# A change to a kernel

A Trainium2 kernel in raw Bass. Each change is traced through the code before it is run; then its result is given, and at the end why.

## The inputs

The reference program's inputs, by name, type and shape:

~~~text
L0_attn_x: float32 [4, 512, 128]
L0_attn_ln_g: float32 [128]
L0_attn_ln_b: float32 [128]
L0_attn_mh_g: float32 [8, 64]
L0_attn_mh_b: float32 [8, 64]
L0_attn_W_up_l: float32 [256, 128]
L0_attn_b_up_l: float32 [256]
L0_attn_W_up_r: float32 [512, 128]
L0_attn_b_up_r: float32 [512]
L0_attn_W_down: float32 [128, 512]
L0_attn_b_down: float32 [128]
L0_attn_conv_w: float32 [4]
L0_attn_conv_b: float32 []
L0_attn_W_skip: float32 [512, 256]
L0_attn_b_skip: float32 [512]
L0_attn_W_i: float32 [8, 256]
L0_attn_b_i: float32 [8]
L0_attn_W_f: float32 [8, 256]
L0_attn_b_f: float32 [8]
L0_attn_W_o: float32 [512, 256]
L0_attn_b_o: float32 [512]
L0_attn_W_q: float32 [512, 256]
L0_attn_b_q: float32 [512]
L0_attn_W_k: float32 [512, 256]
L0_attn_b_k: float32 [512]
L0_attn_W_v: float32 [512, 256]
L0_attn_b_v: float32 [512]
L0_ffn_w_router: float32 [128, 8]
L0_ffn_w1: float32 [8, 128, 512]
L0_ffn_b1: float32 [8, 512]
L0_ffn_w2: float32 [8, 512, 128]
L0_ffn_b2: float32 [8, 128]
~~~

## The kernel

This version passes the check below. Parts that the changes do not touch are left out, as marked.

~~~python
# ... lines 1 to 3 stand in the diff
F32 = mybir.dt.float32
F32R = mybir.dt.float32r
BF16 = mybir.dt.bfloat16
I32 = mybir.dt.int32
U32 = mybir.dt.uint32
ALU = mybir.AluOpType
ACT = mybir.ActivationFunctionType
AX_X = mybir.AxisListType.X
P = 128
D = 128
NT = 16
NB = 4
NC = 4
S = NC * P
NE = 8
F = 512
# ... lines 20 to 24 left out
H = 8
HD = 64
HID = H * HD
NP_ = H // 2
CAP = 15.0
# ... lines 30 to 42 stand in the diff
ROW = {"mhb": 0, "mhg": 512, "bdown": 1024, "cw": 1152, "cb": 1156}
NBROW, NROW = 2048, 1157
class Steps:
    def __init__(self, eng, sem):
        self.eng, self.sem, self.base, self.n = eng, sem, 0, 0
    def did(self, ins):
        ins.then_inc(self.sem, 1)
        self.n += 1
    def do(self, ins):
        self.did(ins)
        self.eng.wait_ge(self.sem, self.base + self.n)
    def settle(self):
        self.eng.wait_ge(self.sem, self.base + self.n)
    def loop(self, i, per):
        self.before = self.base + self.n
        self.base, self.n, self.per = self.before + i * per, 0, per
    def looped(self, count):
        assert self.n == self.per, (self.n, self.per)
        self.base, self.n = self.before + count * self.per, 0
def macaron(nc, x, consts, colpack, rowpack, w_router, w1, w2, b2, wul, wult, wurt, wqt, wkt, wskt, wvt, wot,
# ... lines 63 to 67 left out
    with ExitStack() as ctx:
        def sb(name, shape, dt=F32):
            return ctx.enter_context(nc.sbuf_tensor(name, shape, dt))
        def sem(name):
            return ctx.enter_context(nc.semaphore(name))
        bank = [ctx.enter_context(nc.psum_tensor(f"bank{i}", [P, 512], F32)) for i in range(8)]
        with ExitStack() as first:
            def whole(name, shape):
                return first.enter_context(nc.sbuf_tensor(name, shape, F32))
            W2 = whole("W2", [P, NE, FC, D])
# ... lines 78 to 84 stand in the diff
            XN1 = second.enter_context(nc.sbuf_tensor("XN1", [P, NT, SLOT], F32))
        WQH, WKH, WSKH = (sb(name, [P, 2, HID], F32R) for name in ("WQH", "WKH", "WSKH"))
        XCH = sb("XCH", [P, 2, 512], F32R)
# ... lines 88 to 97 stand in the diff
        B2 = sb("B2", [P, NE, D])
# ... lines 99 to 105 stand in the diff
        HBX = sb("HBX", [P, 2])
# ... lines 107 to 110 left out
        BIAS3 = sb("BIAS3", [65, 4 * HID], BF16)
# ... lines 112 to 118 stand in the diff
        def row(name, w):
# ... lines 120 to 122 left out
        def col(name, i=0, lo=0, hi=P):
            return COLS[lo:hi, COL[name] + i:COL[name] + i + 1]
        ident = const("ident")
# ... lines 126 to 155 left out
        SA = sb("SA", [P, 4, 6])
# ... lines 157 to 176 stand in the diff
        KW = sb("KW", [P, 2, H, HD])
        VX = sb("VX", [P, 2, H, HD + 1])
# ... lines 179 to 187 stand in the diff
        w1r_flat = W1R[:, :, :].rearrange("p i n -> p (i n)")
        H2 = w1r_flat[:, 0:HID].rearrange("p (h d) -> p h d", h=H)
# ... lines 190 to 196 left out
        CREDIT = sb("CREDIT", [1, 10])
        x_loaded = [sem(f"x_loaded_{q}") for q in range(4)]
# ... lines 199 to 204 stand in the diff
        def per_ffn(name):
            return [sem(f"{name}_{f}") for f in range(2)]
        def per_ffn_ring(name, n=RING):
            return [[sem(f"{name}_{f}_{i}") for i in range(n)] for f in range(2)]
# ... lines 209 to 221 left out
        xt_low, xc_high, xc_low = sem("xt_low"), sem("xc_high"), sem("xc_low")
        a_var, a_rstd, z_ready, u_ready = sem("a_var"), sem("a_rstd"), sem("z_ready"), sem("u_ready")
        a_var2, a_rstd2, ubd_ready = sem("a_var2"), sem("a_rstd2"), sem("ubd_ready")
        pj_full, pj_free = sem("pj_full"), [sem(f"pj_free_{i}") for i in range(2)]
        tr_full, tr_free = sem("tr_full"), sem("tr_free")
        tanh_ready, xc_ready, rows_ready = sem("tanh_ready"), sem("xc_ready"), sem("rows_ready")
        rth_ready, m3_ready = sem("rth_ready"), sem("m3_ready")
        dm_full, dm_free, st_full, pt_ready = sem("dm_full"), sem("dm_free"), sem("st_full"), sem("pt_ready")
        hv_full, hv_read, cs_ready, qs_ready = sem("hv_full"), sem("hv_read"), sem("cs_ready"), sem("qs_ready")
        cen_ready, sq_ready, hvar_ready = sem("cen_ready"), sem("sq_ready"), sem("hvar_ready")
        hn_ready, outg_ready = sem("hn_ready"), sem("outg_ready")
        PJ = bank[0:2]
# ... lines 234 to 240 stand in the diff
        NTR = len(TR_USES)
        def pj_bank(use):
            return PJ_USES.index(use) % 2
        def pj_full_at(b, use):
# ... lines 245 to 251 stand in the diff
        def dm_read_at(b, use):
            return dm_free, b * NDM + DM_USES.index(use) + 2
# ... lines 254 to 270 left out
        @block.sync
# ... lines 272 to 278 stand in the diff
            sp.wait_ge(fill_made, 1)
            sp.dma_start(slots[0].rearrange("(k p) w -> p k w", p=P), FILL).then_inc(slots_filled[0], 16)
            sp.dma_start(W1[:, :, :], w1).then_inc(ffn_loaded, 16)
            sp.dma_start(W2[:, :, :, :], w2).then_inc(ffn_loaded, 16)
# ... lines 283 to 311 left out
            for g in range(4):
                sp.wait_ge(ffn_done[1], 4 * g + 4)
                sp.dma_start(out_v[:, 4 * g:4 * g + 4, :], X[:, 4 * g:4 * g + 4, :]).then_inc(out_stored, 16)
            sp.wait_ge(out_stored, 64)
        @block.gpsimd
        def _(pool):
# ... lines 318 to 323 stand in the diff
                lo, hi = GROUPS[f][group]
# ... lines 325 to 327 left out
                step.do(g.tensor_copy(XN[f][:, :, D], const("token")))
            def ffn(f):
                if f == 0:
                    rstd(0, 0)
                rstd(f, 1)
# ... lines 333 to 339 stand in the diff
                pool.wait_ge(slots_filled[f], 16)
# ... lines 341 to 392 left out
        def _(act):
# ... lines 394 to 403 left out
            def ffn(f):
# ... lines 405 to 407 left out
                a.activation(EX[:, :, :], EX[:, :, :], ACT.Exp).then_inc(exp_ready[f], 1)
                if f == 0:
# ... lines 410 to 416 stand in the diff
                def x_block(k, j):
                    act.wait_ge(xbt_full[f], k + 1)
                    a.activation(XBT[:, j % 2, :], bank[j % 2][:, 0:P], ACT.Copy).then_inc(xbt_copied[f], 1)
                def relu(k, j):
                    act.wait_ge(h_full[f], 2 * k + 1)
                    for c in range(2):
                        ins = a.activation(HT[:, j % 2, c, :], bank[2 + j % 2][:, c * P:(c + 1) * P], ACT.Relu,
                                           bias=W1R[:, j % 2, F + c:F + c + 1])
# ... lines 425 to 439 left out
            def head_silu(b):
# ... lines 441 to 448 left out
                a.activation(TH, YH, ACT.Tanh).then_inc(tanh_ready, 1)
            def round_xc(b):
                act.wait_ge(xc_ready, b + 2)
                a.activation(XCH[:, :, :], XC[:, :, :], ACT.Copy).then_inc(xc_high, 1)
# ... lines 453 to 461 stand in the diff
                i = pj_bank(use)
# ... lines 463 to 472 stand in the diff
            def take(b, c, what):
                act.wait_ge(*pj_full_at(b, f"{what}{c}"))
# ... lines 475 to 484 left out
            def decays(b, c, hf):
                n = b * NC + c
                act.wait_ge(pt_ready, 2 * n + 1)
                act.wait_ge(*dm_full_at(b, f"{('even', 'odd')[hf]}{c}"))
                for m in range(4):
                    h = 2 * m + hf
                    ins = a.activation(DT[:, hf, m, :], DM[:, m * P:(m + 1) * P], ACT.Exp, bias=AC[:, c, h:h + 1])
                ins.then_inc(dm_free, 1)
# ... lines 493 to 502 left out
            def out_t(b, c):
                act.wait_ge(*tr_full_at(b, f"o{c}"))
# ... lines 505 to 511 stand in the diff
                    xn_channels(1, 0)
# ... lines 513 to 518 left out
                    xn_channels(1, 1)
# ... lines 520 to 533 stand in the diff
                    head_silu(b + 1)
            def sequence(b, last):
# ... lines 536 to 544 left out
                if not last:
# ... lines 546 to 554 stand in the diff
                for high, weights in ((WVH, WVF), (WOH, WOF), (WURH, WURT)):
                    a.activation(high[:, :], weights[:, :], ACT.Copy).then_inc(w_high, 1)
                for high, weights in ((WQH, WQT), (WKH, WKT), (WSKH, WSKT)):
                    a.activation(high[:, :, :], weights[:, :, :], ACT.Copy).then_inc(w_high, 1)
# ... lines 559 to 562 left out
# ... lines 563 to 574 stand in the diff
            ffn(1)
        @block.tensor
        def _(pe):
            t_ = nc.tensor
            def mm(o, l, r, start=True, stop=True):
                return t_.matmul(o, l, r, start=start, stop=stop, skip_group_check=True)
            def mm3(o, l, r, start=True, stop=True):
                mm(o, l[0], r[0], start, False)
                mm(o, l[0], r[1], False, False)
                return mm(o, l[1], r[0], False, stop)
# ... lines 585 to 600 left out
            def ffn(f):
# ... lines 602 to 612 left out
                if f == 0:
                    pe.wait_ge(attn_loaded, 160)
                    pe.wait_ge(folds_ready, 1)
                    for i, w in enumerate((WVT, WOT)):
                        for j in range(2):
                            ins = mm(bank[4 + 2 * i][:, :], WUL[:, j, :], w[:, j, :], j == 0, j == 1)
                        ins.then_inc(fold_full, 1)
# ... lines 620 to 625 stand in the diff
# ... lines 626 to 662 left out
            def dm_wait(b, use):
                pe.wait_ge(dm_free, b * NDM + DM_USES.index(use) + 1)
                return DM
# ... lines 666 to 674 left out
            def head_x(b):
                pe.wait_ge(xt_low, b + 1)
                for j in range(2):
                    at = slice(j * P, (j + 1) * P)
# ... lines 679 to 691 stand in the diff
                    dst = pj_wait(b, f"{name}{m}")
                    for j in range(2):
                        at = slice(m * P, (m + 1) * P)
                        ins = mm3(dst[:, :], (high[:, j, at], low[:, j, at]), (XCH[:, j, :], XCL[:, j, :]),
                                  j == 0, j == 1)
                    ins.then_inc(pj_full, 1)
# ... lines 698 to 709 stand in the diff
                    ins = t_.transpose(dst[:, m * P:(m + 1) * P], KT[:, m, c * P:(c + 1) * P], ident)
                ins.then_inc(tr_full, 1)
            def project(b, c, what):
                at = slice(c * P, (c + 1) * P)
                i = "vors".index(what)
                if what == "s":
                    parts = [((XCH[:, j, at], XCL[:, j, at]), (WSKH[:, j, :], WSKL[:, j, :])) for j in range(2)]
                else:
                    high, low = {"v": (WVH, WVL), "o": (WOH, WOL), "r": (WURH, WURL)}[what]
                    parts = [((XTH[:, at], XTL[:, at]), (high[:, :], low[:, :]))]
                dst = pj_wait(b, f"{what}{c}")
                mm(dst[:, :], ONES3[:, :], BIAS3[:, i * HID:(i + 1) * HID], True, False)
                for x_, w_ in parts:
                    ins = mm3(dst[:, :], x_, w_, False, x_ is parts[-1][0])
                ins.then_inc(pj_full, 1)
            def decays(b, c, hf):
                dm_wait(b, f"{('even', 'odd')[hf]}{c}")
# ... lines 727 to 740 stand in the diff
                    pe.wait_ge(*pj_read_at(b, "k2"))
                    pe.wait_ge(*pj_read_at(b, "k3"))
                for m in range(4):
                    for hf in range(2):
                        rows = slice(hf * HD, (hf + 1) * HD)
                        ins = mm(SB[hf][:, m * P:(m + 1) * P], KT[rows, m, c * P:(c + 1) * P],
                                 QT[rows, m, c * P:(c + 1) * P])
                        if m == 3:
                            ins.then_inc(st_full, 1)
# ... lines 750 to 783 left out
            def down_out(b, c):
                dst = tr_wait(b, f"d{c}")
                for m in range(4):
                    ins = mm(dst[:, 0:D], OUTT[:, m, :], WDT[:, m, :], m == 0, m == 3)
                ins.then_inc(tr_full, 1)
# ... lines 789 to 799 stand in the diff
# ... lines 800 to 806 left out
                if nxt:
                    project(*nxt, "o")
                if last and c == 3:
# ... lines 810 to 815 stand in the diff
                if nxt:
                    project(*nxt, "r")
# ... lines 818 to 825 left out
                if last and c == 3:
                    for q in range(3):
# ... lines 828 to 833 stand in the diff
                if last:
                    for c in (2, 3):
# ... lines 836 to 860 stand in the diff
            ffn(1)
        @block.vector
        def _(dve):
            v = nc.vector
            step = Steps(dve, dve_step)
            do, did = step.do, step.did
            def bc(ap, shape):
                return ap.unsqueeze(len(ap.shape)).to_broadcast(shape)
# ... lines 869 to 897 left out
            def ffn(f):
# ... lines 899 to 901 left out
# ... lines 902 to 907 stand in the diff
                logits = bank[3][:, 0:NT * NE].rearrange("p (t e) -> p t e", e=NE)
                do(v.tensor_reduce(RT[:, 0, :], logits, AX_X, ALU.max))
                do(v.tensor_tensor(OH[:, :, :], logits, bc(RT[:, 0, :], [P, NT, NE]), ALU.is_equal))
                rev = const("rev").unsqueeze(1).to_broadcast([P, NT, NE])
# ... lines 912 to 919 left out
                do(v.tensor_tensor_scan(INCL[:, :, :].rearrange("p e t -> p (e t)"), const("reset16"),
                                        TOTE[:, :, :].rearrange("p e t -> p (e t)"), 0.0, ALU.mult, ALU.add))
# ... lines 922 to 925 left out
                do(v.tensor_tensor_scan(EB[:, 1, :], const("ones")[:, 0:NE], EB[:, 0, :], 0.0, ALU.mult, ALU.add))
# ... lines 927 to 936 left out
                do(v.tensor_tensor(BE[:, :, :], bc(const("blk"), [P, 24, NE]),
                                   EB[:, 1, :].unsqueeze(1).to_broadcast([P, 24, NE]), ALU.is_ge))
# ... lines 939 to 986 left out
                if f == 0:
# ... lines 988 to 991 left out
# ... lines 992 to 997 stand in the diff
                for j in range(2):
                    ins = v.tensor_copy(BULB[:, j, :], col("bul", j).to_broadcast([P, P]))
# ... lines 1000 to 1011 left out
                did(v.tensor_scalar(WKT[:, :, :], WKT[:, :, :], HD ** -0.5, None, ALU.mult))
# ... lines 1013 to 1019 stand in the diff
                    did(v.tensor_tensor(row(name, HID), bank[5 + 2 * i][:, :], row(name, HID), ALU.add))
# ... lines 1021 to 1025 left out
                did(v.tensor_copy(BIAS3[32:33, :], BMID))
# ... lines 1027 to 1036 stand in the diff
                step.settle()
                v.memset(MIN[:, :], 0.0).then_inc(attn_consts, 1)
# ... lines 1039 to 1061 left out
            def low_weights():
# ... lines 1063 to 1069 left out
                v.memset(CREDIT[:, 0:1], 0.0).then_inc(w_low, 1)
            def low_xt(b):
                dve.wait_ge(*pj_read_at(b, "z"))
                v.tensor_tensor(XTL[:, :], XT[:, :], XTH[:, :].bitcast(F32), ALU.subtract).then_inc(xt_low, 1)
            def low_xc(b):
                dve.wait_ge(xc_high, b + 1)
                v.tensor_tensor(XCL[:, :, :], XC[:, :, :], XCH[:, :, :].bitcast(F32), ALU.subtract).then_inc(xc_low, 1)
            def silu(b):
                dve.wait_ge(tanh_ready, b + 1)
                v.scalar_tensor_tensor(out=XC[:, :, :], in0=TH, scalar=1.0, in1=YH,
                                       op0=ALU.add, op1=ALU.mult).then_inc(xc_ready, 1)
# ... lines 1081 to 1116 stand in the diff
                dve.wait_ge(*tr_full_at(b, f"k{c}"))
                v.tensor_tensor(KW[:, c % 2, :, :], TR[:, :].rearrange("p (h d) -> p h d", h=H),
                                bc(EW[:, c, :], [P, H, HD]), ALU.mult).then_inc(tr_free, 1)
# ... lines 1120 to 1124 left out
            def weigh(b, c, hf):
                n = b * NC + c
                dve.wait_ge(st_full, 2 * n + hf + 1)
                dve.wait_ge(*dm_read_at(b, f"{('even', 'odd')[hf]}{c}"))
                v.tensor_tensor(PT[:, hf, :, :].rearrange("p m t -> p (m t)"), SB[hf][:, :],
                                DT[:, hf, :, :].rearrange("p m t -> p (m t)"), ALU.mult).then_inc(pt_ready, 1)
# ... lines 1131 to 1164 left out
            def variance(b, c):
                dve.wait_ge(sq_ready, b * NC + c + 1)
                do(v.tensor_reduce(HS[:, 1, :], SQ[:, :, :], AX_X, ALU.add))
                v.tensor_scalar(HS[:, 2, :], HS[:, 1, :], 1.0 / HD, 1e-6, ALU.mult, ALU.add).then_inc(hvar_ready, 1)
# ... lines 1169 to 1175 left out
            def update_x(b, c):
                dve.wait_ge(*tr_full_at(b, f"d{c}"))
                t = X[:, bass.ds(b * 4 + c, 1), :].rearrange("p a d -> p (a d)")
# ... lines 1179 to 1186 stand in the diff
                if c:
# ... lines 1188 to 1191 left out
                    second_norm(b + 1)
# ... lines 1193 to 1200 stand in the diff
# ... lines 1201 to 1216 left out
            def sequence(b, last):
                for c in range(NC):
# ... lines 1219 to 1243 stand in the diff
            step.looped(NB - 1)
# ... lines 1245 to 1250 left out
        at, w = CONST[name]
# ... lines 1252 to 1256 left out
    put("mask", np.tile(np.where(p <= c, 0.0, NEG), (1, 4)))
# ... lines 1258 to 1261 left out
    put("rev", np.tile(NE - np.arange(NE), (P, 1)))
    put("thr", np.tile(P * np.arange(NT), (P, 1)))
    put("fill", NT * P + P * np.arange(NBLK)[None, :] + p)
    put("token", P * np.arange(NT)[None, :] + p)
    put("blk", np.tile(np.arange(24), (P, 1)))
    put("reset", np.tile(np.arange(S) % P != 0, (P, 1)))
    put("reset16", np.tile(np.arange(NE * NT) % NT != 0, (P, 1)))
# ... lines 1269 to 1277 left out
    cols = np.zeros((P, NCOL), np.float32)
# ... lines 1279 to 1289 left out
    gates = np.zeros((P, 2, 40), np.float32)
# ... lines 1291 to 1309 left out
~~~

## The check

Each version is built for the chip and then run in the instruction-level simulator with its race detector on. The run must end, and the outputs must be finite and agree with the reference within bounds. A version can fail by a data race, a semaphore race, a deadlock, NaN or inf, wrong values, a read of memory that it has not written, or a refusal by the build. The simulator fills memory that was never written with NaN and refuses most reads of bytes that still belong to an earlier tile.

## Change 1, to the kernel above

~~~diff
--- before.py
+++ after.py
@@ -1,3 +1,4 @@
+import math
 from contextlib import ExitStack
 import concourse.bass as bass
 from concourse import mybir
@@ -30,13 +31,14 @@
 NEG = -1.0e30
 CONST = {}
 _at = 0
-for _n, _w in (("ident", 128), ("tri", 128), ("ones", 128), ("mask", 512), ("sel", 1024), ("decl", 128),
-               ("decr", 4), ("fill", 23), ("token", 16), ("rev", 8), ("thr", 16), ("blk", 24),
-               ("reset", 512), ("reset16", 128)):
+for _n, _w in (("ident", 128), ("tri", 128), ("ones", 128), ("mask", 512), ("fill", 23), ("token", 16), ("rev", 8),
+               ("thr", 16), ("blk", 24), ("reset16", 128), ("sel", 1024), ("decl", 128), ("decr", 4), ("reset", 512)):
     CONST[_n] = (_at, _w)
     _at += _w
 NCONST = _at
-FIRST = CONST["mask"][0]
+FIRST, KEPT = CONST["mask"][0], CONST["sel"][0]
+Q = P // NC
+COPIES = Q // 8
 COL = {"g": 0, "b": 1, "bshift": 2, "bul": 10, "bq": 12, "bk": 16, "bif": 20}
 NCOL = 21
 BROW = {"bv": 0, "bo": 512, "br": 1024, "bsk": 1536}
@@ -78,7 +80,7 @@
             BROWS = whole("BROWS", [P, 4 * HID])
             WQT, WKT, WSKT = (whole(name, [P, 2, HID]) for name in ("WQT", "WKT", "WSKT"))
             WVF, WOF, WURT = (whole(name, [P, HID]) for name in ("WVF", "WOF", "WURT"))
-            WCT, WIFT = whole("WCT", [P, 256]), whole("WIFT", [P, 2, 40])
+            WCT = whole("WCT", [P, 256])
             XT, XC = whole("XT", [P, 512]), whole("XC", [P, 2, 512])
         with ExitStack() as second:
             second.enter_context(nc.sbuf_tensor("BEFORE_XN1", [P, NE * FC * D + 4 * HID], F32))
@@ -88,10 +90,10 @@
         WVH, WOH, WURH, XTH = (sb(name, [P, HID], F32R) for name in ("WVH", "WOH", "WURH", "XTH"))
         WQL, WKL, WSKL = (sb(name, [P, 2, HID], F32R) for name in ("WQL", "WKL", "WSKL"))
         WVL, WOL, WURL = (sb(name, [P, HID], F32R) for name in ("WVL", "WOL", "WURL"))
-        WCL, WIFL = sb("WCL", [P, 256], F32R), sb("WIFL", [P, 2, 40], F32R)
+        WCL = sb("WCL", [P, 256], F32R)
         XTL, XCL = sb("XTL", [P, 512], F32R), sb("XCL", [P, 2, 512], F32R)
         X = sb("X", [P, NT, D])
-        K = sb("K", [P, NCONST])
+        K = sb("K", [P, KEPT])
         COLS = sb("COLS", [P, NCOL])
         ROWS = sb("ROWS", [P, NROW])
         W1 = sb("W1", [P, NE, W1C])
@@ -99,7 +101,8 @@
         WR = sb("WR", [P, NE])
         WUL = sb("WUL", [P, 2, D])
         WULT = sb("WULT", [P, 3 + 256])
-        WCH, WIFH = sb("WCH", [P, 256], F32R), sb("WIFH", [P, 2, 40], F32R)
+        WCH = sb("WCH", [P, 256], F32R)
+        WIFT, WIF4 = sb("WIFT", [P, 2, 40]), sb("WIF4", [P, 2, 2, Q])
         WVT = sb("WVT", [P, 2, HID])
         WOT = sb("WOT", [P, 2, HID])
         WDT = sb("WDT", [P, FC, D])
@@ -112,7 +115,7 @@
         SK23 = sb("SK23", [P, 2, HID])
         BMID = SK23[0:1, :, :].rearrange("p i n -> p (i n)").bitcast(BF16)
         ONES3 = sb("ONES3", [65, P], BF16)
-        SEL3 = sb("SEL3", [72, H * P], BF16)
+        SELQ = sb("SELQ", [P, NC, H * P], BF16)
         def const(name):
             a, w = CONST[name]
             return K[:, a:a + w]
@@ -157,20 +160,26 @@
         LA = sb("LA", [P, 12, 4])
         YH = XNT[:, 0:2, :]
         TH = XNT[:, 2:4, :]
-        TIF = sb("TIF", [40, 512])
-        F15 = sb("F15", [H, 512])
-        FS = sb("FS", [H, 512])
-        GT = sb("GT", [96, 512])
-        MM = sb("MM", [H, 512])
-        MMID = sb("MMID", [H, 512], BF16)
-        M3 = sb("M3", [72, 512], BF16)
-        MIN = sb("MIN", [H, NC + 1])
-        G3 = sb("G3", [H, NC])
-        G3M = sb("G3M", [H, NC, NP_])
+        TIF = sb("TIF", [P, 2, P])
+        F15 = sb("F15", [P, P])
+        FL = sb("FL", [P, 2, P])
+        AG = sb("AG", [P, 2, P])
+        MM = sb("MM", [P, P])
+        REST = sb("REST", [P, P])
+        MHI, MMID = sb("MHI", [P, P], BF16), sb("MMID", [P, P], BF16)
+        M3 = sb("M3", [P, P], BF16)
+        ENDS, CARRY = sb("ENDS", [P, 2, NC]), sb("CARRY", [P, 2, NC])
+        MIN, MINC = sb("MIN", [P, NC + 1]), sb("MINC", [P, NC])
+        PAIR = sb("PAIR", [P, 2])
+        GM = sb("GM", [P, 2, NC * NP_])
+        IO = sb("IO", [P, 192])
+        WHERE = sb("WHERE", [P, 16])
+        SELR, DECLQ, HEADS = (sb(name, [P, P]) for name in ("SELR", "DECLQ", "HEADS"))
+        CMASK, ROWM, PICK = sb("CMASK", [P, NC]), sb("ROWM", [P, NC * NP_]), sb("PICK", [P, NC, H])
+        NMU, BIF = sb("NMU", [P, 2]), sb("BIF", [P, 2])
         AC = sb("AC", [P, NC, H])
         EW = sb("EW", [P, NC, H])
         DEC = sb("DEC", [P, NC, NP_])
-        MINM = sb("MINM", [H, NC, NP_])
         MINB = sb("MINB", [P, NC, NP_])
         E1 = sb("E1", [P, NP_, P])
         QS = sb("QS", [P, NP_, P])
@@ -179,9 +188,8 @@
         RTH = sb("RTH", [P, HID])
         xn_flat = XN0[:, :, :].rearrange("p t w -> p (t w)")
         OT = xn_flat[:, 0:2 * HID].rearrange("p (i n) -> p i n", i=2)
-        sel_at = CONST["sel"][0]
-        GR = [xn_flat[:, 2 * HID:3 * HID], xn_flat[:, 3 * HID:4 * HID],
-              K[:, sel_at:sel_at + HID], K[:, sel_at + HID:sel_at + 2 * HID]]
+        GR23 = sb("GR23", [P, 2, HID])
+        GR = [xn_flat[:, 2 * HID:3 * HID], xn_flat[:, 3 * HID:4 * HID], GR23[:, 0, :], GR23[:, 1, :]]
         SK = [HT[:, i, :, :].rearrange("p c t -> p (c t)") for i in range(2)] + [SK23[:, i, :] for i in range(2)]
         DT = WVT[:, :, :].rearrange("p i (m t) -> p i m t", t=P)
         PT = WOT[:, :, :].rearrange("p i (m t) -> p i m t", t=P)
@@ -199,6 +207,8 @@
         first_loaded, consts_loaded, cols_loaded = sem("first_loaded"), sem("consts_loaded"), sem("cols_loaded")
         ffn_loaded, attn_loaded = sem("ffn_loaded"), sem("attn_loaded")
         cleared, constants_cast = sem("cleared"), sem("constants_cast")
+        counted, picks_ready = sem("counted"), sem("picks_ready")
+        bif_scaled, bif_full, carry_ready = sem("bif_scaled"), sem("bif_full"), sem("carry_ready")
         fill_made, out_stored = sem("fill_made"), sem("out_stored")
         slots_filled = [sem(f"slots_filled_{f}") for f in range(2)]
         dve_step, pool_step = sem("dve_step"), sem("pool_step")
@@ -234,7 +244,7 @@
         TR, DM = bank[2], bank[3]
         SB = bank[4:6]
         NB_ = bank[6:8]
-        PJ_USES = ["z", "x0", "x1", "v0", "o0", "r0", "gates", "q0", "q1", "q2", "q3", "k0", "k1", "k2", "k3", "s0",
+        PJ_USES = ["z", "x0", "x1", "v0", "o0", "gates", "r0", "q0", "q1", "q2", "q3", "k0", "k1", "k2", "k3", "s0",
                    *(f"{what}{c}" for c in range(1, NC) for what in "vors")]
         NPJ = len(PJ_USES)
         TR_USES = ["k0", "k1", "u0", "k2", "u1", "o0", "d0", "k3", "u2", "o1", "d1", "o2", "d2", "o3", "d3"]
@@ -245,7 +255,7 @@
             return pj_full, b * NPJ + PJ_USES.index(use) + 1
         def pj_read_at(b, use):
             return pj_free[pj_bank(use)], b * (NPJ // 2) + PJ_USES.index(use) // 2 + 2
-        DM_USES = ["columns", *(f"{what}{c}" for c in range(NC) for what in ("even", "odd", "state"))]
+        DM_USES = ["carry", "columns", *(f"{what}{c}" for c in range(NC) for what in ("even", "odd", "state"))]
         NDM = len(DM_USES)
         def dm_full_at(b, use):
             return dm_full, b * NDM + DM_USES.index(use) + 1
@@ -272,7 +282,7 @@
         def _(sp):
             for q in range(4):
                 sp.dma_start(X[:, 4 * q:4 * q + 4, :], x_v[:, 4 * q:4 * q + 4, :]).then_inc(x_loaded[q], 16)
-            sp.dma_start(K[:, FIRST:], consts[:, FIRST:]).then_inc(consts_loaded, 16)
+            sp.dma_start(K[:, FIRST:], consts[:, FIRST:KEPT]).then_inc(consts_loaded, 16)
             sp.dma_start(COLS[:, :], colpack).then_inc(cols_loaded, 16)
             sp.dma_start(BROWS[:, :], rowpack[0:NBROW].partition_broadcast(P)).then_inc(cols_loaded, 16)
             sp.dma_start(ROWS[:, :], rowpack[NBROW:NBROW + NROW].partition_broadcast(P)).then_inc(cols_loaded, 16)
@@ -318,6 +328,17 @@
             g = nc.gpsimd
             step = Steps(pool, pool_step)
             step.did(g.memset(MHALF[:, :], -0.5))
+            def count(at, pattern, base, per_partition):
+                n = math.prod(num for _, num in pattern)
+                return g.iota(IO[:, at:at + n], pattern, base=base, channel_multiplier=per_partition,
+                              allow_small_or_imprecise_dtypes=True)
+            step.did(count(0, [[0, 1]], 0, 1))
+            step.did(count(1, [[-Q, 3]], -Q, 1))
+            step.did(count(4, [[8, 3]], 8, 0))
+            step.did(count(8, [[2, 4]], 0, 0))
+            step.did(count(16, [[0, 4], [1, Q]], 0, 0))
+            step.settle()
+            count(144, [[1, NC], [0, H]], 0, 0).then_inc(counted, 1)
             step.did(g.memset(FILL, 0.0))
             step.settle()
             def rstd(f, group):
@@ -333,7 +354,7 @@
                 if f == 0:
                     pool.wait_ge(consts_loaded, 16)
                     g.tensor_copy(FILL[:, :, D], const("fill")).then_inc(fill_made, 1)
-                    for buffer, value in ((ONES3[:, :], 1.0), (M3[:, :], 0.0), (GT[:, :], 0.0), (VX[:, :, :, :], 1.0)):
+                    for buffer, value in ((ONES3[:, :], 1.0), (VX[:, :, :, :], 1.0)):
                         g.memset(buffer, value)
                     g.memset(BIAS3[:, :].bitcast(U32), 0).then_inc(cleared, 1)
                 token_numbers(f)
@@ -410,7 +431,10 @@
                     act.wait_ge(consts_loaded, 16)
                     a.activation(IDB[:, :], ident, ACT.Copy)
                     a.activation(MASKB[:, :], const("mask"), ACT.Copy)
-                    a.activation(SEL3[:, :], const("sel")[0:72, :], ACT.Copy).then_inc(constants_cast, 1)
+                    act.wait_ge(picks_ready, 1)
+                    a.activation(SELQ[:, :, :].rearrange("p c (h s) -> p (c h) s", h=H),
+                                 PICK[:, :, :].rearrange("p c h -> p (c h)").unsqueeze(2).to_broadcast([P, NC * H, P]),
+                                 ACT.Copy).then_inc(constants_cast, 1)
                     for i, dst in enumerate((WVF, WOF)):
                         act.wait_ge(fold_full, 2 * i + 1)
                         a.activation(dst[:, :], bank[4 + 2 * i][:, :], ACT.Copy).then_inc(fold_copied, 1)
@@ -453,9 +477,9 @@
             def head_gates(b):
                 act.wait_ge(*pj_full_at(b, "gates"))
                 i = pj_bank("gates")
-                a.activation(TIF[0:H, :], PJ[i][0:H, :], ACT.Tanh, scale=1.0 / CAP, bias=col("bif", 0, 0, H))
-                a.activation(TIF[32:32 + H, :], PJ[i][32:32 + H, :], ACT.Tanh, scale=1.0 / CAP,
-                             bias=col("bif", 0, 32, 32 + H)).then_inc(pj_free[i], 1)
+                a.activation(TIF[:, 1, :], PJ[i][:, P:2 * P], ACT.Tanh, scale=1.0 / CAP, bias=BIF[:, 1:2])
+                a.activation(TIF[:, 0, :], PJ[i][:, 0:P], ACT.Tanh, scale=1.0 / CAP, bias=BIF[:, 0:1])\
+                 .then_inc(pj_free[i], 1)
             def head_qk(b, m):
                 use = f"q{m}" if m < 4 else f"k{m - 4}"
                 act.wait_ge(*pj_full_at(b, use))
@@ -463,10 +487,10 @@
                 a.activation(QKT[:, m, :], PJ[i][:, :], ACT.Identity, bias=col("bq", m)).then_inc(pj_free[i], 1)
             def head_columns(b):
                 act.wait_ge(*dm_full_at(b, "columns"))
-                cols = DM[:, 0:NC * 96].rearrange("p (c r) -> p c r", c=NC)
-                per_chunk = DM[:, 384:384 + 2 * NC * NP_].rearrange("p (i c m) -> p i c m", i=2, c=NC)
-                a.activation(AC[:, :, :], cols[:, :, 0:H], ACT.Copy)
-                a.activation(EW[:, :, :], cols[:, :, 64:64 + H], ACT.Exp)
+                cols = DM[:, 0:2 * P].rearrange("p (i c r) -> p i c r", i=2, c=NC)
+                per_chunk = DM[:, 2 * P:2 * P + 2 * NC * NP_].rearrange("p (i c m) -> p i c m", i=2, c=NC)
+                a.activation(AC[:, :, :], cols[:, 0, :, 0:H], ACT.Copy)
+                a.activation(EW[:, :, :], cols[:, 1, :, 0:H], ACT.Exp)
                 a.activation(MINB[:, :, :], per_chunk[:, 1], ACT.Copy)
                 a.activation(DEC[:, :, :], per_chunk[:, 0], ACT.Exp).then_inc(dm_free, 1)
                 act.wait_ge(*dm_read_at(b, "columns"))
@@ -505,7 +529,8 @@
                 a.activation(OUTT[:, :, :].rearrange("p m t -> p (m t)"), TR[:, :], ACT.Copy).then_inc(tr_free, 1)
             def chunk(b, c, last):
                 nxt = (b, c + 1) if c < NC - 1 else None if last else (b + 1, 0)
-                decays(b, c, 0)
+                if c:
+                    decays(b, c, 0)
                 if c >= 2:
                     out_t(b, c - 2)
                 if last and c == 3:
@@ -520,14 +545,14 @@
                 if nxt:
                     take(*nxt, "o")
                 state_decays(b, c)
+                if c == NC - 1 and not last:
+                    round_xc(b + 1)
+                    head_gates(b + 1)
                 if nxt:
                     take(*nxt, "r")
                 if c < NC - 1:
                     take(*nxt, "s")
-                elif not last:
-                    round_xc(b + 1)
-                    head_gates(b + 1)
-                else:
+                elif last:
                     xn_channels(1, 2)
                 if c == 2 and not last:
                     head_in(b + 1)
@@ -546,9 +571,9 @@
                     for m in range(4, 8):
                         head_qk(b + 1, m)
                     take(b + 1, 0, "s")
+                    head_columns(b + 1)
+                    decays(b + 1, 0, 0)
                 out_t(b, 3)
-                if not last:
-                    head_columns(b + 1)
             def split_weights():
                 act.wait_ge(y_full[0], NBLK)
                 act.wait_ge(attn_consts, 1)
@@ -563,12 +588,13 @@
             take(0, 0, "v")
             take(0, 0, "o")
             round_xc(0)
+            head_gates(0)
             take(0, 0, "r")
-            head_gates(0)
             for m in range(8):
                 head_qk(0, m)
             take(0, 0, "s")
             head_columns(0)
+            decays(0, 0, 0)
             with act.Fori(0, NB - 1) as b:
                 sequence(b, False)
             sequence(NB - 1, True)
@@ -620,6 +646,10 @@
                         for j in range(2):
                             ins = mm(bank[5 + 2 * i][:, :], BULB[:, j, :], w[:, j, :], j == 0, j == 1)
                         ins.then_inc(fold_full, 1)
+                    pe.wait_ge(bif_scaled, 1)
+                    for i in range(2):
+                        ins = mm(bank[3][:, P + i:P + i + 1], HEADS[32 * i:32 * i + H, :], col("bif", 0, 32 * i, 32 * i + H))
+                    ins.then_inc(bif_full, 1)
                     pe.wait_ge(fold_copied, 2)
                     pe.wait_ge(attn_consts, 1)
                 pe.wait_ge(ffn_loaded, 48)
@@ -679,13 +709,21 @@
                     mm3(pj_wait(b, f"x{j}")[:, :], (WCH[:, at], WCL[:, at]), (XTH[:, :], XTL[:, :]))\
                         .then_inc(pj_full, 1)
             def head_gates(b):
-                pe.wait_ge(xc_low, b + 1)
+                pe.wait_ge(xc_ready, b + 2)
                 dst = pj_wait(b, "gates")
-                for j in range(2):
-                    ins = mm3(dst[0:40, :], (WIFH[:, j, :], WIFL[:, j, :]), (XCH[:, j, :], XCL[:, j, :]),
-                              j == 0, j == 1)
+                for w in (1, 0):
+                    for j in range(2):
+                        for c in range(NC):
+                            ins = mm(dst[c * Q:(c + 1) * Q, w * P:(w + 1) * P], WIF4[:, j, w, :],
+                                     XC[:, j, c * P:(c + 1) * P], j == 0, j == 1)
                 ins.then_inc(pj_full, 1)
+            def head_carry(b):
+                pe.wait_ge(carry_ready, b + 1)
+                mm(dm_wait(b, "carry")[:, 0:2 * NC], SELR[:, :], ENDS[:, :, :].rearrange("p i c -> p (i c)"))\
+                    .then_inc(dm_full, 1)
             def head_qk(b, high, low, name, between=None):
+                if name == "q":
+                    pe.wait_ge(xc_low, b + 1)
                 for m in range(4):
                     if m == 1 and between:
                         between()
@@ -698,12 +736,10 @@
             def head_columns(b):
                 pe.wait_ge(rows_ready, b + 1)
                 dst = dm_wait(b, "columns")
-                for c in range(NC):
-                    t_.transpose(dst[:, c * 96:(c + 1) * 96], GT[:, c * P:(c + 1) * P], ident[0:96, 0:96])
-                for i, per_chunk in enumerate((G3M, MINM)):
-                    ins = mm(dst[:, 384 + i * NC * NP_:384 + (i + 1) * NC * NP_], const("decl")[0:H, :],
-                             per_chunk[:, :, :].rearrange("p c m -> p (c m)"))
-                ins.then_inc(dm_full, 1)
+                for i in range(2):
+                    t_.transpose(dst[:, i * P:(i + 1) * P], AG[:, i, :], ident)
+                mm(dst[:, 2 * P:2 * P + 2 * NC * NP_], DECLQ[:, :], GM[:, :, :].rearrange("p i n -> p (i n)"))\
+                    .then_inc(dm_full, 1)
             def k_tokens(b, c):
                 dst = tr_wait(b, f"k{c}")
                 for m in range(4):
@@ -727,14 +763,12 @@
                 mm(DM[:, :], IDB[:, :], MASKB[:, :], True, False)
                 for m in range(4):
                     h = 2 * m + hf
-                    ins = mm(DM[:, m * P:(m + 1) * P], SEL3[:, h * P:(h + 1) * P], M3[:, c * P:(c + 1) * P],
-                             False, m == 3)
+                    ins = mm(DM[:, m * P:(m + 1) * P], SELQ[:, c, h * P:(h + 1) * P], M3[:, :], False, m == 3)
                 ins.then_inc(dm_full, 1)
             def state_decays(b, c):
                 dm_wait(b, f"state{c}")
                 for m in range(4):
-                    ins = mm(DM[:, m * P:(m + 1) * P], SEL3[:, 2 * m * P + HD:2 * m * P + HD + P],
-                             M3[:, c * P:(c + 1) * P])
+                    ins = mm(DM[:, m * P:(m + 1) * P], SELQ[:, c, 2 * m * P + HD:2 * m * P + HD + P], M3[:, :])
                 ins.then_inc(dm_full, 1)
             def scores(b, c):
                 if c == 0:
@@ -789,11 +823,10 @@
             def chunk(b, c, last):
                 more = c < NC - 1
                 nxt = (b, c + 1) if more else None if last else (b + 1, 0)
-                if c == 0:
-                    pe.wait_ge(m3_ready, b + 1)
-                decays(b, c, 0)
-                scores(b, c)
-                if c == 0:
+                if c:
+                    decays(b, c, 0)
+                    scores(b, c)
+                else:
                     k_tokens(b, 0)
                 if c >= 2:
                     transpose_out(b, c - 2)
@@ -810,6 +843,8 @@
                     xn_channels(1, 1)
                 if more:
                     k_tokens(b, c + 1)
+                elif not last:
+                    head_gates(b + 1)
                 state_decays(b, c)
                 if last and c == 3:
                     xn_channels(1, 2)
@@ -828,6 +863,11 @@
                         logits(1, q)
                 if c == 2 and not last:
                     head_x(b + 1)
+            def open_sequence(b):
+                head_columns(b)
+                pe.wait_ge(m3_ready, b + 1)
+                decays(b, 0, 0)
+                scores(b, 0)
             def sequence(b, last):
                 for c in range(NC):
                     chunk(b, c, last)
@@ -836,25 +876,25 @@
                         transpose_out(b, c)
                         down_out(b, c)
                     return
-                head_gates(b + 1)
-                head_qk(b + 1, WQH, WQL, "q")
+                head_qk(b + 1, WQH, WQL, "q", lambda: head_carry(b + 1))
                 transpose_out(b, 2)
                 head_qk(b + 1, WKH, WKL, "k", lambda: down_out(b, 2))
                 project(b + 1, 0, "s")
+                open_sequence(b + 1)
                 transpose_out(b, 3)
-                head_columns(b + 1)
                 down_out(b, 3)
             ffn(0)
             pe.wait_ge(w_low, 1)
             head_z(0)
             head_x(0)
-            for what in "vor":
-                project(0, 0, what)
+            project(0, 0, "v")
+            project(0, 0, "o")
             head_gates(0)
-            head_qk(0, WQH, WQL, "q")
+            project(0, 0, "r")
+            head_qk(0, WQH, WQL, "q", lambda: head_carry(0))
             head_qk(0, WKH, WKL, "k")
             project(0, 0, "s")
-            head_columns(0)
+            open_sequence(0)
             with pe.Fori(0, NB - 1) as b:
                 sequence(b, False)
             sequence(NB - 1, True)
@@ -902,6 +942,8 @@
                 if f == 0:
                     layer_norm(0, 0)
                 layer_norm(f, 1)
+                if f == 0:
+                    gate_masks()
                 dve.wait_ge(logits_full[f], 4)
                 dve.wait_ge(first_loaded, 32)
                 dve.wait_ge(consts_loaded, 16)
@@ -992,6 +1034,44 @@
                     low_xt(0)
                 for q in range(2 - f, 4):
                     combine(f, q)
+            def gate_masks():
+                def where(i):
+                    return WHERE[:, i:i + 1]
+                dve.wait_ge(counted, 1)
+                do(v.tensor_scalar(WHERE[:, 0:3], IO[:, 1:4], 0.0, None, ALU.is_ge))
+                do(v.tensor_reduce(where(4), WHERE[:, 0:3], AX_X, ALU.add))
+                do(v.scalar_tensor_tensor(out=where(5), in0=where(4), scalar=-float(Q), in1=IO[:, 0:1],
+                                          op0=ALU.mult, op1=ALU.add))
+                do(v.tensor_scalar(WHERE[:, 6:9], IO[:, 4:7], where(5), None, ALU.is_le))
+                do(v.tensor_reduce(where(9), WHERE[:, 6:9], AX_X, ALU.add))
+                do(v.scalar_tensor_tensor(out=where(10), in0=where(9), scalar=-8.0, in1=where(5),
+                                          op0=ALU.mult, op1=ALU.add))
+                do(v.tensor_scalar(WHERE[:, 12:15], IO[:, 9:12], where(10), None, ALU.is_le))
+                do(v.tensor_reduce(where(11), WHERE[:, 12:15], AX_X, ALU.add))
+                did(v.tensor_scalar(SELR[:, :], IO[:, 16:144], where(5), None, ALU.is_equal))
+                did(v.tensor_scalar(HEADS[:, :].rearrange("p (a h) -> p a h", h=H),
+                                    IO[:, 16:24].unsqueeze(1).to_broadcast([P, P // H, H]), where(10), None,
+                                    ALU.is_equal))
+                did(v.tensor_scalar(CMASK[:, :], IO[:, 144:144 + NC * H:H], where(4), None, ALU.is_equal))
+                did(v.tensor_scalar(NMU[:, 0:1], where(9), 1.0, -1.0, ALU.is_ge, ALU.mult))
+                did(v.tensor_scalar(NMU[:, 1:2], where(9), 2.0, -1.0, ALU.is_ge, ALU.mult))
+                did(v.scalar_tensor_tensor(out=where(15), in0=where(11), scalar=-2.0, in1=where(10),
+                                           op0=ALU.mult, op1=ALU.add))
+                did(v.tensor_scalar(where(0), where(9), 3.0, -1.0, ALU.is_lt, ALU.mult))
+                did(v.tensor_scalar(where(1), where(9), 0.0, None, ALU.is_equal))
+                step.settle()
+                heads = IO[:, 16:24].unsqueeze(1).to_broadcast([P, NC, H])
+                do(v.tensor_scalar(PICK[:, :, :], heads, where(10), where(0), ALU.is_equal, ALU.mult))
+                v.scalar_tensor_tensor(out=PICK[:, :, :].rearrange("p c h -> p (c h)"), in0=IO[:, 144:144 + NC * H],
+                                       scalar=where(4), in1=PICK[:, :, :].rearrange("p c h -> p (c h)"),
+                                       op0=ALU.is_equal, op1=ALU.mult).then_inc(picks_ready, 1)
+                rowm = ROWM[:, :].rearrange("p (c m) -> p c m", c=NC)
+                pairs = IO[:, 16:20].unsqueeze(1).to_broadcast([P, NC, NP_])
+                do(v.tensor_scalar(rowm, pairs, where(11), where(1), ALU.is_equal, ALU.mult))
+                did(v.tensor_tensor(rowm, rowm, bc(CMASK[:, :], [P, NC, NP_]), ALU.mult))
+                did(v.tensor_scalar(DECLQ[:, :].rearrange("p (o e) -> p o e", o=2),
+                                    bc(IO[:, 16:18], [P, 2, HD]), where(15), None, ALU.is_equal))
+                step.settle()
             def attn_setup():
                 dve.wait_ge(attn_loaded, 160)
                 dve.wait_ge(cols_loaded, 48)
@@ -1013,7 +1093,11 @@
                 did(v.tensor_scalar(COLS[:, COL["bk"]:COL["bk"] + 4], COLS[:, COL["bk"]:COL["bk"] + 4],
                                     HD ** -0.5, None, ALU.mult))
                 did(v.tensor_scalar(WDT[:, :, :], WDT[:, :, :], 0.5, None, ALU.mult))
-                did(v.tensor_scalar(col("bif"), col("bif"), 1.0 / CAP, None, ALU.mult))
+                v.tensor_scalar(col("bif"), col("bif"), 1.0 / CAP, None, ALU.mult).then_inc(bif_scaled, 1)
+                for j in range(2):
+                    for w in range(2):
+                        did(v.tensor_copy(WIF4[:, j, w, :].rearrange("p (i h) -> p i h", h=H),
+                                          WIFT[:, j, 32 * w:32 * w + H].unsqueeze(1).to_broadcast([P, COPIES, H])))
                 did(v.tensor_tensor(row("bsk", HID), row("bsk", HID), row("mhb", HID), ALU.add))
                 for i, name in enumerate(("bv", "bo")):
                     dve.wait_ge(fold_full, 2 * i + 2)
@@ -1027,10 +1111,10 @@
                 do(v.tensor_tensor(rows, rows, BMID, ALU.subtract))
                 did(v.tensor_copy(BIAS3[64:65, :], rows))
                 step.settle()
-                did(v.tensor_copy(WCH[:, :], WCT[:, :]))
-                do(v.tensor_copy(WIFH[:, :, :], WIFT[:, :, :]))
+                dve.wait_ge(bif_full, 1)
+                did(v.tensor_copy(BIF[:, :], bank[3][:, P:P + 2]))
+                do(v.tensor_copy(WCH[:, :], WCT[:, :]))
                 did(v.tensor_tensor(WCL[:, :], WCT[:, :], WCH[:, :].bitcast(F32), ALU.subtract))
-                did(v.tensor_tensor(WIFL[:, :, :], WIFT[:, :, :], WIFH[:, :, :].bitcast(F32), ALU.subtract))
                 for i, s in enumerate((*pj_free, tr_free, xc_ready, pt_ready, dm_free, hv_read,
                                        outg_ready, hn_ready, qs_ready)):
                     v.memset(CREDIT[:, i:i + 1], 0.0).then_inc(s, 1)
@@ -1081,36 +1165,35 @@
             def reset_state():
                 did(v.memset(CS[:, :, 0:HD], 0.0))
                 v.memset(CS[:, :, HD:HD + 1], 1.0).then_inc(cs_ready, 1)
-            def gate_scans(b, between=None):
+            def gate_scans(b):
                 dve.wait_ge(*pj_read_at(b, "gates"))
-                do(v.tensor_scalar(F15[:, :], TIF[32:32 + H, :], CAP, None, ALU.mult))
-                do(v.tensor_tensor_scan(FS[:, :], const("reset")[0:H, :], F15[:, :], 0.0, ALU.mult, ALU.add))
-                do(v.scalar_tensor_tensor(out=GT[0:H, :], in0=TIF[0:H, :], scalar=CAP, in1=FS[:, :],
+                do(v.tensor_scalar(F15[:, :], TIF[:, 1, :], CAP, None, ALU.mult))
+                do(v.tensor_tensor_scan(FL[:, 0, :], const("ones"), F15[:, :], 0.0, ALU.mult, ALU.add))
+                do(v.scalar_tensor_tensor(out=AG[:, 0, :], in0=TIF[:, 0, :], scalar=CAP, in1=FL[:, 0, :],
                                           op0=ALU.mult, op1=ALU.subtract))
-                for c in range(NC):
-                    if c == 1 and between:
-                        between()
-                    at = slice(c * P, (c + 1) * P)
-                    do(v.tensor_tensor_scan(MM[:, at], GT[0:H, at], GT[0:H, at], MIN[:, c:c + 1], ALU.max, ALU.max))
-                    if c < NC - 1:
-                        last = slice((c + 1) * P - 1, (c + 1) * P)
-                        do(v.tensor_tensor(MIN[:, c + 1:c + 2], FS[:, last], MM[:, last], ALU.add))
+                do(v.tensor_tensor_scan(FL[:, 1, :], AG[:, 0, :], AG[:, 0, :], NEG, ALU.max, ALU.max))
+                v.tensor_tensor(ENDS[:, :, :], bc(FL[:, :, P - 1], [P, 2, NC]),
+                                CMASK[:, :].unsqueeze(1).to_broadcast([P, 2, NC]), ALU.mult).then_inc(carry_ready, 1)
             def gate_rows(b):
-                m4 = MM[:, :].rearrange("p (c t) -> p c t", c=NC)
-                a4 = GT[0:H, :].rearrange("p (c t) -> p c t", c=NC)
-                did(v.tensor_tensor(GT[64:64 + H, :].rearrange("p (c t) -> p c t", c=NC), a4,
-                                    bc(m4[:, :, P - 1], [H, NC, P]), ALU.subtract))
-                do(v.tensor_tensor(G3[:, :], MIN[:, 0:NC], m4[:, :, P - 1], ALU.subtract))
-                heads = const("decr")[0:H, :].unsqueeze(1).to_broadcast([H, NC, NP_])
-                did(v.tensor_tensor(G3M[:, :, :], bc(G3[:, :], [H, NC, NP_]), heads, ALU.mult))
-                do(v.tensor_tensor(MINM[:, :, :], bc(MIN[:, 0:NC], [H, NC, NP_]), heads, ALU.mult))
-                v.memset(CREDIT[:, 0:1], 0.0).then_inc(rows_ready, 1)
-                do(v.tensor_copy(M3[0:H, :], MM[:, :]))
-                do(v.tensor_tensor(MM[:, :], MM[:, :], M3[0:H, :], ALU.subtract))
-                do(v.tensor_copy(MMID[:, :], MM[:, :]))
-                did(v.tensor_copy(M3[32:32 + H, :], MMID[:, :]))
-                do(v.tensor_tensor(MM[:, :], MM[:, :], MMID[:, :], ALU.subtract))
-                v.tensor_copy(M3[64:64 + H, :], MM[:, :]).then_inc(m3_ready, 1)
+                dve.wait_ge(*dm_full_at(b, "carry"))
+                v.tensor_copy(CARRY[:, :, :].rearrange("p i c -> p (i c)"), DM[:, 0:2 * NC]).then_inc(dm_free, 1)
+                dve.wait_ge(*dm_read_at(b, "carry"))
+                do(v.tensor_tensor_scan(MIN[:, 1:NC + 1], CARRY[:, 1, :], CARRY[:, 0, :], 0.0, ALU.max, ALU.add))
+                do(v.tensor_tensor(MINC[:, :], MIN[:, 0:NC], CMASK[:, :], ALU.mult))
+                do(v.tensor_reduce(PAIR[:, 1:2], MINC[:, :], AX_X, ALU.add))
+                do(v.tensor_scalar(MM[:, :], FL[:, 1, :], PAIR[:, 1:2], None, ALU.max))
+                did(v.tensor_copy(MHI[:, :], MM[:, :]))
+                did(v.tensor_scalar(AG[:, 1, :], AG[:, 0, :], MM[:, P - 1:P], None, ALU.subtract))
+                did(v.tensor_tensor(PAIR[:, 0:1], PAIR[:, 1:2], MM[:, P - 1:P], ALU.subtract))
+                step.settle()
+                v.tensor_tensor(GM[:, :, :], bc(PAIR[:, :], [P, 2, NC * NP_]),
+                                ROWM[:, :].unsqueeze(1).to_broadcast([P, 2, NC * NP_]), ALU.mult).then_inc(rows_ready, 1)
+                do(v.scalar_tensor_tensor(out=REST[:, :], in0=MHI[:, :], scalar=NMU[:, 0:1], in1=MM[:, :],
+                                          op0=ALU.mult, op1=ALU.add))
+                do(v.tensor_copy(MMID[:, :], REST[:, :]))
+                do(v.scalar_tensor_tensor(out=REST[:, :], in0=MMID[:, :], scalar=NMU[:, 1:2], in1=REST[:, :],
+                                          op0=ALU.mult, op1=ALU.add))
+                v.tensor_copy(M3[:, :], REST[:, :]).then_inc(m3_ready, 1)
             def take_k(b, c):
                 if c == 0:
                     dve.wait_ge(*dm_read_at(b, "columns"))
@@ -1179,8 +1262,9 @@
                 v.tensor_tensor(t, t, TR[:, 0:D], ALU.add).then_inc(tr_free, 1)
             def chunk(b, c, last):
                 more = c < NC - 1
-                weigh(b, c, 0)
-                if c == 0:
+                if c:
+                    weigh(b, c, 0)
+                else:
                     take_k(b, 0)
                 if c >= 2:
                     update_x(b, c - 2)
@@ -1193,8 +1277,9 @@
                 weigh(b, c, 1)
                 scale_q(b, c)
                 if c == 3 and not last:
+                    low_xc(b + 1)
+                    gate_scans(b + 1)
                     take_r(b + 1, 0)
-                    low_xc(b + 1)
                 if more:
                     take_r(b, c + 1)
                 if last and c == 0:
@@ -1219,25 +1304,24 @@
                     chunk(b, c, last)
                 if not last:
                     reset_state()
-                    gate_scans(b + 1, lambda: variance(b, 3))
-                    update_x(b, 2)
                     gate_rows(b + 1)
-                else:
-                    variance(b, 3)
-                    update_x(b, 2)
+                variance(b, 3)
+                update_x(b, 2)
                 gate(b, 3)
                 if not last:
                     add_u(b + 1)
+                    weigh(b + 1, 0, 0)
                 update_x(b, 3)
             ffn(0)
             add_u(0)
             reset_state()
             silu(0)
             low_xc(0)
+            gate_scans(0)
             take_r(0, 0)
-            gate_scans(0)
             gate_rows(0)
-            PER = 69
+            weigh(0, 0, 0)
+            PER = 64
             with dve.Fori(0, NB - 1) as b:
                 step.loop(b, PER)
                 sequence(b, False)
~~~

### Trace

1. The hunks, in order:
- Constants: CONST reordered; K shrinks to KEPT; Q = 32, COPIES = 4.
- SBUF: WIFT leaves the `whole` group, WIFL leaves the `sb` group, WIF4 and SELQ are added, and gate tiles become [P, ...]. GR23 replaces the K alias.
- Semaphores: `counted`, `picks_ready`, `bif_scaled`, `bif_full`, `carry_ready`.
- PJ_USES: "gates" before "r0". DM_USES: "carry" first.
- SP: the K load ends at KEPT.
- Pool: iotas into IO; memsets of M3 and GT dropped.
- ACT: SELQ cast, head_gates over [P, 2, P], head_columns layout, and decays(b,0,0) moved to the end of the previous sequence. round_xc and head_gates come before take "r".
- PE: bif matmuls in bank 3; head_gates reads XC and waits on `xc_ready`; head_carry; the `xc_low` wait moves to head_qk; open_sequence.
- DVE: gate_masks, WIF4 copies, BIF copy, new gate_scans and gate_rows, weigh moved, PER 64.

2. Constants. ident, tri, ones, mask, fill, token, rev, thr, blk and reset16 precede "sel", so `K[:, FIRST:]` loaded from `consts[:, FIRST:KEPT]` has equal widths. gate_scans takes `const("ones")`, 128 wide, matching [P, P]. The printed uses of sel, decl, decr and reset are all replaced.

3. Step count. Old gate_scans had 3 + 4 + 3 = 10 steps and old gate_rows 9, in all 19. New gate_scans has 4 (F15, FL0, AG0, FL1; ENDS goes to `carry_ready`). New gate_rows has MIN, MINC, PAIR1, MM, MHI, AG1, PAIR0, REST, MMID, REST: 10. The total is 14, five fewer, and 69 − 5 = 64 = PER.

4. PJ rotation. z 0, x0 1, x1 2, v0 3, o0 4, gates 5, r0 6, q0 7. NPJ is 16 + 12 = 28, even. PE in chunk 3 issues v0, o0, gates, r0. ACT takes v, o, then head_gates, then r. gates uses bank 1 after v0, which ACT has already released. The orders agree.

5. DM rotation. After state3 come carry, columns, even0. PE issues head_carry within the q matmuls, then head_columns and decays in open_sequence. DVE releases carry in gate_rows and ACT releases columns in head_columns. head_carry needs only `carry_ready`, from gate_scans, which needs only the gates read by ACT. No cycle appears in the printed lines.

6. Gate masks. IO[1:4] holds p − 32, p − 64, p − 96, so for p = 70 where(4) = 2, where(5) = 6, where(9) = 0 and where(10) = 6. For p = 31, where(5) = 31, where(9) = 3, where(10) = 7. IO[:, 144:176] fits in 192. Each iota is settled or is the one carrying `counted`, and DVE waits on it. PICK is complete before `picks_ready`, and ACT waits for that before SELQ.

7. head_gates outputs: `dst[c * Q:(c + 1) * Q, ...]` start at partitions 0, 32, 64, 96, one quadrant each. Groups interleaved over c sit in different quadrants, so a start in one does not clear another's bits. The w = 0 groups start after the w = 1 groups end, on other columns. All 128 rows are written before ACT reads them. Sound.

8. bif matmuls: operands at rows 0:8 and 32:40 on both sides, output [P, 1] in bank 3 at columns 128 and 129. HEADS is settled in gate_masks, and `bif_scaled` follows on DVE. DVE waits on `bif_full` before copying BIF; the `do` on WCH then waits for both. PE's next wait on `attn_consts` comes before the later FFN work. The placement of the logits reads around attn_setup is partly left out.

9. head_gates now reads `XC[:, j, c * P:(c + 1) * P]` instead of XCH and XCL. Who else touches those bytes? The `whole` tensors are released when their `with` ends, and so is `second`, so WQH starts at the same base. In floats, W2 is 4096 (FC = 4, as WDT is indexed by m up to 3), BROWS to 6144, WQT/WKT/WSKT to 9216, WVF/WOF/WURT to 10752, WCT to 11008, XT to 11520, XC to 12544. The permanent ones: WQH/WKH/WSKH to 3072, XCH to 4096, WVH/WOH/WURH/XTH to 6144, WQL/WKL/WSKL to 9216, WVL/WOL/WURL to 10752, WCL to 11008, XTL to 11520, XCL to 12544. XCL is XC. BEFORE_XN1, at NE*FC*D + 4*HID = 6144, confirms the layout. The 80 floats of WIFT and WIFL leave both lists, so the match holds after the change.

10. Therefore `low_xc` writes XC in place: `v.tensor_tensor(XCL, XC, XCH...)` after `dve.wait_ge(xc_high, b + 1)`. Formerly PE waited on `xc_low` and read the finished halves. Now PE must finish its XC reads before DVE overwrites. Is it ordered in the loop? In chunk 3 PE issues head_gates(b+1), then state_decays(b,3). ACT runs state_decays(b,3), whose body is left out but whose DM use is state3, then round_xc(b+1), which raises `xc_high`. The Trainium skill's TensorE page states that matmuls complete in program order, so dm_full for state3 implies the gate matmuls have finished. The loop is closed through that chain.

11. Is the prologue ordered the same way? PE: `project(0, 0, "v")`, `project(0, 0, "o")`, `head_gates(0)`, `project(0, 0, "r")`. ACT: take v, take o, `round_xc(0)`, `head_gates(0)`. take "o" waits on pj_full_at(0, "o0") = 5; head_gates(0) on PE raises it to 6. round_xc(0) waits only on `xc_ready` ≥ 2, the same value PE waits on. So after o0 is full, ACT may finish round_xc and set xc_high = 1 while PE is among its 16 fp32 gate matmuls. DVE runs `silu(0)`, then `low_xc(0)`, whose only wait is xc_high ≥ 1. Nothing carries a completion of head_gates(0) to DVE before that write: its first such wait is in gate_scans(0), issued after low_xc(0).

12. Could another wait cover this? PE's gates bank needs only v0 released. ACT's wait for gates stands after round_xc. No state_decays lies between in the prologue. The read of XC by PE and the write of XCL by DVE, on the same bytes, are unordered, and a race detector need not see the wrong timing to report it.

13. Weighing: counts, bank rotation and masks close. The loop's in-place overwrite is protected by state3, but the first sequence lacks that link. The expected first failure is a data race on XC/XCL between PE head_gates(0) and DVE low_xc(0). Wrong gate values would be only a possible consequence of it.

Verdict before the run: it fails with a data race (chance of passing: 8 in 100).

### Result

The version failed with a data race.

~~~text
PsumBankConflict: PSUM bank conflict (core 0): PE WRITE(bank3) and the earlier PE WRITE(bank3) both use PSUM bank 3, partitions 0-31, and nothing orders them: the earlier instruction is PE instruction #43 and engine PE is only synchronized with PE instructions through #34. PSUM collision: two Tensor Engine matmuls from different row tiles (stationary operands at SBUF partitions 0 and 32, tiling mode 32x128) write the same PSUM bank quadrant (partitions 0-127 and 0-127) without ordering. The PE array runs different row tiles of one tiling mode concurrently; on trn2 this is NRT error 1004 (PSUM_COLLISION) at 4 or more fp32 columns per matmul and silently wrong sums at 1-2 columns.
Prior Instruction I-1448 :  PE Matmult wait:S[bif_scaled]>=1 out=[dt.float32@bank3_set+128:[[512, 128], [1, 1]]] in=[dt.float32@COLS_set+20:[[21, 8], [1, 1]], dt.float32@HEADS_set:[[128, 8], [1, 128]]] start_tensor_calc=True stop_tensor_calc=True tile_size=(32, 128) tile_position=(0, 0) 
Current Instruction I-1449 :  PE Matmult out=[dt.float32@bank3_set+129:[[512, 128], [1, 1]]] in=[dt.float32@COLS_set+692:[[21, 8], [1, 1]], dt.float32@HEADS_set+4096:[[128, 8], [1, 128]]] start_tensor_calc=True stop_tensor_calc=True tile_size=(32, 128) tile_position=(32, 0)  update:S[bif_full]++1
~~~

## Trying a fix

The message names two PE writes to bank 3: I-1448 at column 128 with HEADS and COLS rows starting at partition 0, and I-1449 at column 129 with rows starting at 32. These are the two bif matmuls, added with no wait between them. Their row tiles, 0 and 32, can run concurrently, and both outputs cover all four quadrants of the bank, so queue order and separate columns do not suffice. Step 8 missed this. The first matmul must complete before the second starts: each can raise `bif_full` with PE waiting, and DVE must then count 2. A second fault stands in steps 11 and 12: `low_xc(0)` may overwrite XC during `head_gates(0)`. ACT's gate wait must precede `round_xc(0)`.

~~~diff
--- before.py
+++ after.py
@@ -588,6 +588,6 @@
             take(0, 0, "v")
             take(0, 0, "o")
+            head_gates(0)
             round_xc(0)
-            head_gates(0)
             take(0, 0, "r")
             for m in range(8):
@@ -649,6 +649,7 @@
                     pe.wait_ge(bif_scaled, 1)
                     for i in range(2):
-                        ins = mm(bank[3][:, P + i:P + i + 1], HEADS[32 * i:32 * i + H, :], col("bif", 0, 32 * i, 32 * i + H))
-                    ins.then_inc(bif_full, 1)
+                        mm(bank[3][:, P + i:P + i + 1], HEADS[32 * i:32 * i + H, :], col("bif", 0, 32 * i, 32 * i + H))\
+                            .then_inc(bif_full, 1)
+                        pe.wait_ge(bif_full, i + 1)
                     pe.wait_ge(fold_copied, 2)
                     pe.wait_ge(attn_consts, 1)
@@ -1112,5 +1113,5 @@
                 did(v.tensor_copy(BIAS3[64:65, :], rows))
                 step.settle()
-                dve.wait_ge(bif_full, 1)
+                dve.wait_ge(bif_full, 2)
                 did(v.tensor_copy(BIF[:, :], bank[3][:, P:P + 2]))
                 do(v.tensor_copy(WCH[:, :], WCT[:, :]))
~~~

The PE wait puts the second bif matmul after the first one's completion, and DVE copies bank 3 into BIF at count 2. In the prologue, `xc_high` now follows ACT's wait for the full gates bank, so `low_xc(0)` follows PE's XC reads. PE's gate matmuls wait for `xc_ready`, not for `xc_high`, so the swap closes no cycle, and step counts stay. The remaining risk is a fault in left-out lines that the collision hid, such as another reuse of memory. Chance of passing: 77 in 100.

The patched version passed the check.

The pass confirms the cure of the collision on bank 3, though not on a chip. The swap was not tested alone, so the XC race is not proven by a run. "The first matmul must complete" holds while both write one bank from different row tiles. "Must precede" is too strong: DVE could itself wait for the gates before `low_xc(0)`. `round_xc(0)` gives up overlapping the gate matmuls; PE's wait for count 2 is more than the collision needs.

## Why change 1 failed

The deciding rule is in the Trainium skill's PSUM page: different row tiles may not write one PSUM bank at the same time, and software must order them. Before the change there were no bif matmuls: ACT read `col("bif", ...)` directly as its bias. A chip could be harmed: the page gives error 1004 at 4 or more fp32 columns and silently wrong sums at 1-2, and each output here is one column wide.

The trace in hindsight. Right outcome by a wrong cause: step 13 expected the race on XC/XCL. Step 8 decided it: it saw "operands at rows 0:8 and 32:40" and "bank 3 at columns 128 and 129", but did not check two row tiles against one bank.

The second fault, steps 9 to 12, is supported by the printed code: XC and XCL both span floats 11520 to 12544, and in the prologue `low_xc` waits only on `xc_high`.

ACT's wait inside state_decays in step 10 and the logits reads in step 8 rested on left-out lines. Step 5 is too narrow where it says head_carry "needs only `carry_ready`": it also calls `dm_wait(b, "carry")`, which waits on `dm_free`.

To carry over. When a change adds matmuls whose stationary operands start at different 32-row partitions, check that unordered ones of one tiling mode do not write the same quadrant of one PSUM bank; the vendor's wording rules out the whole bank. Disjoint columns of one bank do not separate row tiles.
